# Pacing of the scatter-add DMAs that write expert outputs back to the output rows

A Trainium2 kernel in raw Bass, reviewed for correctness before it was run.

## The reference

~~~python
import numpy as np
import jax
import jax.numpy as jnp
def _softmax(x, axis=-1):
    return jax.nn.softmax(x, axis=axis)
def _gelu(x):
    return jax.nn.gelu(x, approximate=True)
def _silu(x):
    return jax.nn.silu(x)
def _sigmoid(x):
    return jax.nn.sigmoid(x)
def _layernorm(x, axis=-1, eps=1e-05):
    m = jnp.mean(x, axis=axis, keepdims=True)
    v = jnp.var(x, axis=axis, keepdims=True)
    return (x - m) / jnp.sqrt(v + eps)
def _scatter_add(tgt, idx, src, axis=0):
    return tgt.at[idx].add(src)
def _segment_sum(src, seg, n):
    return jax.ops.segment_sum(src, seg, n)
kernel_name = 'mk_xattn_ffn_d1_seqx_r8_8b2222'
def setup_inputs(seed: int=0):
    np.random.seed(seed)
    _w = jnp.asarray
    def _rec_inputs():
        import jax
        import jax.numpy as jnp
        _rk = jax.random.key(seed)
        x = -0.0003929 + 0.9999 * jax.random.normal(jax.random.fold_in(_rk, 1), (8, 128, 128), jnp.float32)
        _lenS = 128 - jax.random.randint(jax.random.fold_in(_rk, 7), (8,), 0, max(1, 128 // 4) + 1, jnp.int32)
        _lenS2 = 120 - jax.random.randint(jax.random.fold_in(_rk, 8), (8,), 0, max(1, 120 // 4) + 1, jnp.int32)
        _ctx_1024P = jax.random.normal(jax.random.fold_in(_rk, 11), (8, 16, 128), jnp.float32)
        _ctx_1024c = jax.random.dirichlet(jax.random.fold_in(_rk, 511), 0.3 * jnp.ones((16,), jnp.float32), (8, 120))
        _ctx_1024t = jnp.einsum('bsk,bkd->bsd', _ctx_1024c, _ctx_1024P)
        _ctx_1024t = _ctx_1024t * jax.lax.rsqrt(jnp.mean(jnp.square(_ctx_1024t)) + 1e-12) * 0.953939
        ctx_1024 = 2.81802e-05 + 1.00001 * (_ctx_1024t + 0.3 * jax.random.normal(jax.random.fold_in(_rk, 611), (8, 120, 128), jnp.float32))
        return (x, ctx_1024)
    x, ctx_1024 = _rec_inputs()
    def _L0_xattn_setup():
        import jax, jax.numpy as jnp
        import numpy as np
        key = jax.random.key(seed)
        ks = jax.random.split(key, 9)
        B, S, D = (8, 256, 128)
        Qd = Kd = Vd = 128
        s = 1.0 / np.sqrt(D)
        return {'query': jax.random.normal(ks[0], (B, S, D), jnp.float32), 'key': jax.random.normal(ks[1], (B, S, D), jnp.float32), 'value': jax.random.normal(ks[2], (B, S, D), jnp.float32), 'Wq': jax.random.normal(ks[3], (D, Qd), jnp.float32) * s, 'bq': jnp.zeros((Qd,), jnp.float32), 'Wk': jax.random.normal(ks[4], (D, Kd), jnp.float32) * s, 'bk': jnp.zeros((Kd,), jnp.float32), 'Wv': jax.random.normal(ks[5], (D, Vd), jnp.float32) * s, 'bv': jnp.zeros((Vd,), jnp.float32)}
    _L0_xattn_all = _L0_xattn_setup()
    _L0_xattn_in = {k: v for k, v in _L0_xattn_all.items() if k in ('Wq', 'bq', 'Wk', 'bk', 'Wv', 'bv')}
    del _L0_xattn_all
    def _L0_ffn_setup():
        import jax, jax.numpy as jnp
        import numpy as np
        NUM_EXPERTS = 8
        TOP_K = 2
        DIM = 128
        HIDDEN = 512
        B, S = (2, 128)
        key = jax.random.key(seed)
        k_x, k_g, k_1, k_2, k_3 = jax.random.split(key, 5)
        s_d = 1.0 / np.sqrt(DIM)
        s_h = 1.0 / np.sqrt(HIDDEN)
        return {'x': jax.random.normal(k_x, (B, S, DIM), dtype=jnp.float32), 'gate_w': jax.random.normal(k_g, (NUM_EXPERTS, DIM), dtype=jnp.float32) * s_d, 'w1': jax.random.normal(k_1, (NUM_EXPERTS, HIDDEN, DIM), dtype=jnp.float32) * s_d, 'w2': jax.random.normal(k_2, (NUM_EXPERTS, DIM, HIDDEN), dtype=jnp.float32) * s_h, 'w3': jax.random.normal(k_3, (NUM_EXPERTS, HIDDEN, DIM), dtype=jnp.float32) * s_d}
    _L0_ffn_all = _L0_ffn_setup()
    _L0_ffn_in = {k: v for k, v in _L0_ffn_all.items() if k in ('gate_w', 'w1', 'w2', 'w3')}
    del _L0_ffn_all
    return {'x': x, 'ctx_1024': ctx_1024, 'L0_xattn_Wq': _L0_xattn_in['Wq'], 'L0_xattn_bq': _L0_xattn_in['bq'], 'L0_xattn_Wk': _L0_xattn_in['Wk'], 'L0_xattn_bk': _L0_xattn_in['bk'], 'L0_xattn_Wv': _L0_xattn_in['Wv'], 'L0_xattn_bv': _L0_xattn_in['bv'], 'L0_ffn_gate_w': _L0_ffn_in['gate_w'], 'L0_ffn_w1': _L0_ffn_in['w1'], 'L0_ffn_w2': _L0_ffn_in['w2'], 'L0_ffn_w3': _L0_ffn_in['w3']}
def reference(x, ctx_1024, L0_xattn_Wq, L0_xattn_bq, L0_xattn_Wk, L0_xattn_bk, L0_xattn_Wv, L0_xattn_bv, L0_ffn_gate_w, L0_ffn_w1, L0_ffn_w2, L0_ffn_w3):
    import jax
    import jax.numpy as jnp
    def _L0_xattn_ref(query, key, value, Wq, bq, Wk, bk, Wv, bv):
        import jax, jax.numpy as jnp
        import numpy as np
        Q = jnp.einsum('bsd,de->bse', query, Wq) + bq
        K = jnp.einsum('bsd,de->bse', key, Wk) + bk
        V = jnp.einsum('bsd,de->bse', value, Wv) + bv
        scale = 1.0 / jnp.sqrt(jnp.asarray(K.shape[-1], Q.dtype))
        scores = jnp.einsum('bqe,bke->bqk', Q, K) * scale
        attn = jax.nn.softmax(scores, axis=-1)
        return jnp.einsum('bqk,bkv->bqv', attn, V)
    def _L0_ffn_ref(x, gate_w, w1, w2, w3):
        import jax, jax.numpy as jnp
        import numpy as np
        NUM_EXPERTS = 8
        TOP_K = 2
        DIM = 128
        HIDDEN = 512
        B, S = (2, 128)
        orig_shape = x.shape
        xt = x.reshape(-1, orig_shape[-1])
        scores = xt @ gate_w.T
        top_vals, top_idx = jax.lax.top_k(scores, TOP_K)
        top_w = jax.nn.softmax(top_vals, axis=-1)
        combine = jnp.einsum('tke,tk->te', jax.nn.one_hot(top_idx, NUM_EXPERTS, dtype=xt.dtype), top_w)
        h = jax.nn.silu(jnp.einsum('td,ehd->eth', xt, w1)) * jnp.einsum('td,ehd->eth', xt, w3)
        ye = jnp.einsum('eth,edh->etd', h, w2)
        y = jnp.einsum('te,etd->td', combine, ye)
        return y.reshape(orig_shape)
    x = x + _L0_xattn_ref(_layernorm(x, axis=-1), ctx_1024, ctx_1024, L0_xattn_Wq, L0_xattn_bq, L0_xattn_Wk, L0_xattn_bk, L0_xattn_Wv, L0_xattn_bv)
    x = x + _L0_ffn_ref(_layernorm(x, axis=-1), L0_ffn_gate_w, L0_ffn_w1, L0_ffn_w2, L0_ffn_w3)
    return x
_drawn_inputs = setup_inputs
def setup_inputs(seed=0):
    import zlib
    import numpy as np
    out = dict(_drawn_inputs(seed))
    spreads = {'L0_xattn_bq': (0.0, 0.1), 'L0_xattn_bk': (0.0, 0.1), 'L0_xattn_bv': (0.0, 0.1)}
    factors = {}
    for name, (base, spread) in spreads.items():
        noise = np.random.default_rng([zlib.crc32(name.encode()), seed]).standard_normal(out[name].shape)
        drawn = base * np.exp(spread * noise) if base else spread * noise
        out[name] = jnp.asarray(drawn.astype(out[name].dtype))
    for name, factor in factors.items():
        out[name] = (out[name] * factor).astype(out[name].dtype)
    return out
~~~

## The kernel before

This version passed the check below.

~~~python
from contextlib import ExitStack
import concourse.bass as bass
from concourse import mybir
F32 = mybir.dt.float32
BF16 = mybir.dt.bfloat16
I32 = mybir.dt.int32
U32 = mybir.dt.uint32
ALU = mybir.AluOpType
ACT = mybir.ActivationFunctionType
AX = mybir.AxisListType
P = 128
def build(nc, x, ctxT, small, bv, w1T, w3T, w2T, out):
    B, S, D = x.shape
    C = ctxT.shape[1] // B
    E = small.shape[1] - 3 * D - 2
    H = w1T.shape[1] // E
    HC = H // P
    assert S == P and D == P and E == 8 and 4 * P <= 512 and H == 512
    G, TG = 2, B // 2
    TOK = B * S
    K2 = 2
    NPAIR = K2 * B
    NT = K2 * TOK // P + E + 2
    EPS = 1e-5
    SCALE = float(D) ** -0.5
    DR = D + K2
    tok_rows = nc.dram_tensor("tok_rows", [TOK, DR], F32, kind="Internal").ap()
    with ExitStack() as ctx:
        def sb(name, shape, dt=F32):
            return ctx.enter_context(nc.sbuf_tensor(name, shape, dt))
        def sem(name):
            return ctx.enter_context(nc.semaphore(name))
        bank = [ctx.enter_context(nc.psum_tensor(f"bank{i}", [P, 512], F32)) for i in range(8)]
        x_sb = sb("x_sb", [P, B, D])
        ctxT_sb = sb("ctxT_sb", [P, B, C])
        small_sb = sb("small_sb", [P, 3 * D + E + 2])
        wq_sb, wk_sb, wv_sb = (small_sb[:, c * D:(c + 1) * D] for c in range(3))
        gwT_sb = small_sb[:, 3 * D:3 * D + E]
        bq_sb = small_sb[:, 3 * D + E:3 * D + E + 1]
        bk_sb = small_sb[:, 3 * D + E + 1:3 * D + E + 2]
        bv_sb = sb("bv_sb", [P, D])
        w1_sb = sb("w1_sb", [P, E * H])
        w3_sb = sb("w3_sb", [P, E * H])
        w2_sb = sb("w2_sb", [P, E * H])
        ident = sb("ident", [P, P])
        before = sb("before", [P, P], BF16)
        ones = sb("ones", [P, P], BF16)
        iota_lane = sb("iota_lane", [P, P], BF16)
        iota_tile = sb("iota_tile", [P, NT], I32)
        iota_step = sb("iota_step", [P, E], I32)
        lane_id = sb("lane_id", [P, 1])
        tile_id = sb("tile_id", [P, B])
        iota_raw = sb("iota_raw", [P, P + 1 + B + NT], I32)
        iota_tilef = sb("iota_tilef", [P, NT])
        spare_row = sb("spare_row", [P, 1])
        minus_half = sb("minus_half", [P, B])
        zeros8 = sb("zeros8", [P, E])
        zero_w = sb("zero_w", [P, P], BF16)
        warm = sb("warm", [P, 1])
        stats = sb("stats", [P, 2, B, 6])
        meanvar = sb("meanvar", [P, 2, B, 2])
        vareps = sb("vareps", [P, 2, B])
        rstd = sb("rstd", [P, 2, B])
        xb = sb("xb", [P, B, D])
        xn = sb("xn", [P, B, D])
        xnT = sb("xnT", [P, B, P])
        qT = sb("qT", [P, B, P])
        kT = sb("kT", [P, B, C])
        v_sb = sb("v_sb", [C, B, D])
        smax = sb("smax", [P, B])
        nmax = sb("nmax", [P, B])
        probs = sb("probs", [P, B, C])
        psums = sb("psums", [P, B])
        rsum = sb("rsum", [P, B])
        pT = sb("pT", [C, B, P])
        x1 = sb("x1", [P, B, D])
        tok = sb("tok", [P, B, DR])
        x2n = tok[:, :, 0:D]
        x2nT = sb("x2nT", [P, B, P])
        gate = sb("gate", [P, B, E])
        top = sb("top", [P, B, 8])
        topi = sb("topi", [P, B, 8], U32)
        vdiff = sb("vdiff", [P, B])
        vexp = sb("vexp", [P, B])
        vden = sb("vden", [P, B])
        oh = sb("oh", [P, K2, B, E])
        member = sb("member", [P, B + 1, E], BF16)
        pick = sb("pick", [P, K2, B, E])
        rankf = sb("rankf", [P, K2, B])
        ranki = sb("ranki", [P, K2, B], I32)
        rtile = sb("rtile", [P, K2, B], I32)
        slane = sb("slane", [P, K2, B])
        lane_oh = sb("lane_oh", [P, K2, B, P], BF16)
        over = sb("over", [P, E, E])
        ntile = sb("ntile", [P, E])
        tend = sb("tend", [P, E])
        tbase = sb("tbase", [P, E])
        pickt = sb("pickt", [P, K2, B, E])
        ptile = sb("ptile", [P, K2, B])
        stile = sb("stile", [P, K2, B])
        tile_oh = sb("tile_oh", [P, K2, B, 3, NT], BF16)
        passed = sb("passed", [P, NT, E])
        expf = sb("expf", [P, NT])
        expc = sb("expc", [P, NT])
        pack1 = sb("pack1", [P, NT // 2 - 1])
        expert3 = sb("expert3", [P, NT // 2 - 1], I32)
        tcount = sb("tcount", [P, 1], I32)
        npairs_less2 = sb("npairs_less2", [P, 1], I32)
        slot_id = sb("slot_id", [P, NT])
        second_w = sb("second_w", [P, NT])
        first_w = sb("first_w", [P, NT])
        empty = sb("empty", [P, NT])
        spare = sb("spare", [P, NT])
        gather_id = sb("gather_id", [P, NT], U32)
        add_id = sb("add_id", [P, NT], U32)
        gid = [sb(f"gid{p}", [P, 1], U32) for p in range(2)]
        aid = [sb(f"aid{p}", [P, 1], U32) for p in range(2)]
        xg = [sb(f"xg{p}", [P, DR]) for p in range(2)]
        wpart = [sb(f"wpart{p}", [P, 1]) for p in range(2)]
        wsel = [sb(f"wsel{p}", [P, 1]) for p in range(2)]
        xgT = [sb(f"xgT{p}", [P, P]) for p in range(2)]
        sil = [sb(f"sil{p}", [P, H]) for p in range(2)]
        hid = [sb(f"hid{p}", [P, H]) for p in range(2)]
        hidT = [sb(f"hidT{p}", [P, H]) for p in range(2)]
        y_sb = [sb(f"y_sb{p}", [P, D]) for p in range(2)]
        ps_turn, ps_q, ps_k, ps_v, ps_s, ps_pT, ps_av, ps_rank = bank
        ps_gate = [ps_q, ps_k]
        ps_rank = [ps_pT, ps_rank]
        ps_fill = ps_v
        ps_xT, ps_y, ps_hT = bank[0], bank[3], bank[6]
        ps_a, ps_b = [bank[1], bank[2]], [bank[4], bank[5]]
        s_x = [sem(f"s_x_in{g}") for g in range(G)]
        s_small, s_bv = sem("s_small"), sem("s_bv")
        s_ctx = sem("s_ctx")
        s_w1, s_w3, s_w2 = sem("s_w1"), sem("s_w3"), sem("s_w2")
        s_raw = sem("s_raw")
        s_const = sem("s_const")
        s_zero, s_warm = sem("s_zero"), sem("s_warm")
        s_stat, s_mv, s_eps, s_rstd, s_xb = (sem(n) for n in ("s_stat", "s_mv", "s_eps", "s_rstd", "s_xb"))
        s_xn, s_x2n = sem("s_xn"), sem("s_x2n")
        s_turn, s_xnT = sem("s_turn"), sem("s_xnT")
        s_q, s_qT, s_k, s_kT, s_v, s_vsb = (sem(n) for n in ("s_q", "s_qT", "s_k", "s_kT", "s_v", "s_vsb"))
        s_score, s_smax, s_nmax, s_probs, s_rsum = (
            sem(n) for n in ("s_score", "s_smax", "s_nmax", "s_probs", "s_rsum"))
        s_pTp, s_pT, s_av, s_x1 = (sem(n) for n in ("s_pTp", "s_pT", "s_av", "s_x1"))
        s_turn2, s_x2nT, s_gate = sem("s_turn2"), sem("s_x2nT"), sem("s_gate")
        s_stored, s_rows = sem("s_stored"), sem("s_rows")
        s_vd, s_ve, s_pw = sem("s_vd"), sem("s_ve"), sem("s_pw")
        s_mem, s_rank, s_route = sem("s_mem"), sem("s_rank"), sem("s_route")
        s_lane, s_tile, s_fill, s_tab, s_ids, s_slot = (
            sem(n) for n in ("s_lane", "s_tile", "s_fill", "s_tab", "s_ids", "s_slot"))
        s_ready = sem("s_ready")
        s_gid, s_aid, s_gat = sem("s_gid"), sem("s_aid"), [sem(f"s_gat{p}") for p in range(2)]
        s_xT, s_xgT, s_a, s_b, s_sil, s_hid, s_hT, s_hidT, s_y, s_ysb, s_add = (
            sem(n) for n in ("s_xT", "s_xgT", "s_a", "s_b", "s_sil", "s_hid", "s_hT", "s_hidT",
                             "s_y", "s_ysb", "s_add"))
        s_wpart, s_wsel = sem("s_wpart"), sem("s_wsel")
        def grp(t, g):
            return t[:, g * TG:(g + 1) * TG]
        def pairs_of(eng):
            eng.wait_ge(s_tab, 1)
            return eng.value_load(npairs_less2[0:1, 0:1], min_val=TOK * K2 // P // 2 - 2,
                                  max_val=(NT - 2) // 2 - 2) + 2
        block = ctx.enter_context(nc.Block())
        @block.sync
        def _(sp):
            xv = x.rearrange("b s d -> s b d")
            cv = ctxT.rearrange("d (b c) -> d b c", b=B)
            sp.dma_start(grp(x_sb, 0), grp(xv, 0)).then_inc(s_x[0], 16)
            sp.dma_start(small_sb[:, :], small).then_inc(s_small, 16)
            sp.dma_start(ctxT_sb[:, :, :], cv).then_inc(s_ctx, 16)
            sp.dma_start(grp(x_sb, 1), grp(xv, 1)).then_inc(s_x[1], 16)
            sp.dma_start(bv_sb[:, :], bv.rearrange("(o d) -> o d", o=1).broadcast_to([P, D])).then_inc(s_bv, 16)
            half = E * H // 2
            for w_sb, w, s_w in ((w1_sb, w1T, s_w1), (w3_sb, w3T, s_w3), (w2_sb, w2T, s_w2)):
                for c in range(2):
                    sp.dma_start(w_sb[:, c * half:(c + 1) * half], w[:, c * half:(c + 1) * half]).then_inc(s_w, 16)
            rows = tok_rows.rearrange("(b s) d -> s b d", s=S)
            base_rows = out[0:TOK, :].rearrange("(b s) d -> s b d", s=S)
            for g in range(G):
                sp.wait_ge(s_x1, (g + 1) * TG)
                sp.dma_start(grp(base_rows, g), grp(x1, g)).then_inc(s_stored, 16)
            sp.dma_start(out[TOK:TOK + P, :], x1[:, 0, :]).then_inc(s_stored, 16)
            sp.wait_ge(s_x2n, B)
            sp.wait_ge(s_pw, 3)
            sp.dma_start(rows, tok[:, :, :]).then_inc(s_rows, 16)
            sp.wait_ge(s_stored, 48)
            sp.wait_ge(s_rows, 16)
        @block.gpsimd
        def _(pool):
            nc.gpsimd.memset(ident[:, :], 0.0).then_inc(s_raw, 1)
            nc.gpsimd.memset(before[:, :], 1.0).then_inc(s_raw, 1)
            nc.gpsimd.memset(ones[:, :], 1.0).then_inc(s_const, 1)
            nc.gpsimd.memset(minus_half[:, :], -0.5).then_inc(s_const, 1)
            nc.gpsimd.memset(zero_w[:, :], 0.0).then_inc(s_const, 1)
            pool.wait_ge(s_raw, 2)
            nc.gpsimd.affine_select(out=ident[:, :], in_=ident[:, :], compare_op=ALU.not_equal, fill=1.0,
                                    base=0, pattern=[[-1, P]], channel_multiplier=1).then_inc(s_const, 1)
            nc.gpsimd.affine_select(out=before[:, :], in_=before[:, :], compare_op=ALU.is_gt, fill=0.0,
                                    base=0, pattern=[[1, P]], channel_multiplier=-1).then_inc(s_const, 1)
            def rsqrt(n, g):
                k = n * G + g
                pool.wait_ge(s_const, 5)
                pool.wait_ge(s_eps, k + 1)
                nc.gpsimd.tensor_tensor(grp(rstd[:, n], g), grp(vareps[:, n], g), minus_half[:, 0:TG],
                                        ALU.pow).then_inc(s_rstd, 1)
            rsqrt(0, 0)
            for at, n, pattern, b, m in ((0, P, [[1, P]], 0, 0), (P, 1, [[0, 1]], 0, 1),
                                         (P + 1, B, [[P, B]], P, 0), (P + 1 + B, NT, [[1, NT]], 0, 0)):
                nc.gpsimd.iota(iota_raw[:, at:at + n], pattern=pattern, base=b,
                               channel_multiplier=m).then_inc(s_raw, 1)
            for t, pattern, b, m in ((iota_tile, [[1, NT]], 0, 0), (iota_step, [[P, E]], 0, 0)):
                nc.gpsimd.iota(t[:, :], pattern=pattern, base=b, channel_multiplier=m).then_inc(s_const, 1)
            rsqrt(0, 1)
            pool.wait_ge(s_raw, 6)
            for t, at in ((iota_lane, 0), (lane_id, P), (tile_id, P + 1), (iota_tilef, P + 1 + B)):
                nc.gpsimd.tensor_copy(t[:, :], iota_raw[:, at:at + t.shape[1]]).then_inc(s_const, 1)
            nc.gpsimd.tensor_scalar(spare_row[:, :], iota_raw[:, P:P + 1], float(TOK + P), None,
                                    ALU.add).then_inc(s_const, 1)
            pool.wait_ge(s_bv, 16)
            for g in range(G):
                pool.wait_ge(s_x[g], 16)
                nc.gpsimd.tensor_tensor(grp(xb, g), grp(x_sb, g), bv_sb[:, :].unsqueeze(1).broadcast_to([P, TG, D]),
                                        ALU.add).then_inc(s_xb, 1)
            rsqrt(1, 0)
            rsqrt(1, 1)
            def gather(p, ids):
                pool.wait_ge(s_rows, 16)
                nc.gpsimd.indirect_dma_start(
                    xg[p][:, :], None, tok_rows[:, :],
                    bass.IndirectOffsetOnAxis(ap=ids, axis=0)).then_inc(s_gat[p], 16)
            pool.wait_ge(s_ids, 1)
            for p in range(2):
                gather(p, gather_id[:, p:p + 1])
            def add_tile(i, p, free=True):
                pool.wait_ge(s_ids, 2)
                if free:
                    pool.wait_ge(s_add, 16 * i)
                nc.gpsimd.tensor_copy(aid[p][:, :], add_id[:, bass.ds(i, 1)]).then_inc(s_aid, 1)
                pool.wait_ge(s_ysb, i + 1)
                pool.wait_ge(s_aid, i + 1)
                pool.sem_inc(s_ready, 1)
                nc.gpsimd.indirect_dma_start(
                    out[:, :], bass.IndirectOffsetOnAxis(ap=aid[p][:, 0:1], axis=0), y_sb[p][:, :], None,
                    compute_op=ALU.add).then_inc(s_add, 16)
            def gather_next(i, p, gathers):
                pool.wait_ge(s_gat[p], gathers)
                nc.gpsimd.tensor_copy(gid[p][:, :], gather_id[:, bass.ds(i, 1)]).then_inc(s_gid, 1)
                pool.wait_ge(s_xT, i - 1)
                pool.wait_ge(s_wsel, i - 1)
                pool.wait_ge(s_gid, i - 1)
                pool.sem_inc(s_ready, 1)
                gather(p, gid[p][:, :])
            n = pairs_of(pool)
            gather_next(2, 0, 16)
            gather_next(3, 1, 16)
            pool.wait_ge(s_stored, 48)
            add_tile(0, 0, False)
            with pool.Fori(1, n - 1) as j:
                gather_next(2 * j + 2, 0, 16 * j + 16)
                add_tile(2 * j - 1, 1)
                gather_next(2 * j + 3, 1, 16 * j + 16)
                add_tile(2 * j, 0)
            add_tile(2 * n - 3, 1)
            add_tile(2 * n - 2, 0)
            add_tile(2 * n - 1, 1)
            pool.wait_ge(s_add, 32 * n)
        @block.scalar
        def _(act):
            def copy_kT(g):
                act.wait_ge(s_k, g + 1)
                nc.scalar.activation(grp(kT, g), ps_k[:, 0:TG * C], ACT.Identity,
                                     bias=bk_sb[:, 0:1]).then_inc(s_kT, 1)
            def copy_v(g):
                act.wait_ge(s_v, g + 1)
                nc.scalar.activation(grp(v_sb, g), ps_v[0:C, :], ACT.Copy).then_inc(s_vsb, 1)
            def copy_xnT(g):
                act.wait_ge(s_turn, g + 1)
                nc.scalar.activation(grp(xnT, g), ps_turn[:, :], ACT.Copy).then_inc(s_xnT, 1)
            def copy_qT(g):
                act.wait_ge(s_q, g + 1)
                nc.scalar.activation(grp(qT, g), ps_q[:, :], ACT.Identity,
                                     bias=bq_sb[:, 0:1]).then_inc(s_qT, 1)
            def softmax(g):
                act.wait_ge(s_nmax, g + 1)
                for t in range(g * TG, (g + 1) * TG):
                    k = t % TG
                    ins = nc.scalar.activation(probs[:, t, :], ps_s[:, k * C:(k + 1) * C], ACT.Exp,
                                               bias=nmax[:, t:t + 1], scale=SCALE,
                                               accum_out=psums[:, t:t + 1])
                    ins.then_inc(s_probs, 1)
            def copy_pT(g):
                act.wait_ge(s_pTp, g + 1)
                nc.scalar.activation(grp(pT, g), ps_pT[0:C, :], ACT.Copy).then_inc(s_pT, 1)
            def copy_x2nT(g):
                act.wait_ge(s_turn2, g + 1)
                nc.scalar.activation(grp(x2nT, g), ps_turn[:, :], ACT.Copy).then_inc(s_x2nT, 1)
            act.wait_ge(s_zero, 2)
            nc.scalar.activation(warm[:, :], zeros8[:, 0:1], ACT.Exp).then_inc(s_warm, 1)
            act.wait_ge(s_small, 16)
            copy_kT(0)
            copy_v(0)
            copy_xnT(0)
            copy_qT(0)
            copy_kT(1)
            copy_xnT(1)
            softmax(0)
            copy_pT(0)
            copy_qT(1)
            copy_v(1)
            softmax(1)
            copy_pT(1)
            copy_x2nT(0)
            copy_x2nT(1)
            act.wait_ge(s_vd, 1)
            nc.scalar.activation(vexp[:, :], vdiff[:, :], ACT.Exp).then_inc(s_ve, 1)
            act.wait_ge(s_warm, 1)
            nc.scalar.activation(warm[:, :], zeros8[:, 0:1], ACT.Silu).then_inc(s_warm, 1)
            def silu(i, q, free):
                act.wait_ge(s_a, i + 1)
                if free:
                    act.wait_ge(s_hid, i - 1)
                nc.scalar.activation(sil[q][:, :], ps_a[q][:, :], ACT.Silu).then_inc(s_sil, 1)
            def copy_hidT(i, p, free):
                act.wait_ge(s_hT, i + 1)
                if free:
                    act.wait_ge(s_y, i - 1)
                nc.scalar.activation(hidT[p][:, :], ps_hT[:, :], ACT.Copy).then_inc(s_hidT, 1)
            n = pairs_of(act)
            silu(0, 0, False)
            copy_hidT(0, 0, False)
            silu(1, 1, False)
            copy_hidT(1, 1, False)
            silu(2, 0, True)
            with act.Fori(1, n - 1) as j:
                for p in range(2):
                    copy_hidT(2 * j + p, p, True)
                    silu(2 * j + p + 1, 1 - p, True)
            copy_hidT(2 * n - 2, 0, True)
            silu(2 * n - 1, 1, True)
            copy_hidT(2 * n - 1, 1, True)
        @block.vector
        def _(dve):
            dve_ = nc.vector
            dve_.memset(member[:, B, :], 0.0).then_inc(s_zero, 1)
            dve_.memset(zeros8[:, :], 0.0).then_inc(s_zero, 1)
            def norm_stats(n, g, src):
                k = n * G + g
                for t in range(g * TG, (g + 1) * TG):
                    if n:
                        dve.wait_ge(s_x1, t + 1)
                    ins = dve_.bn_stats(stats[:, n, t, :], src[:, t, :])
                ins.then_inc(s_stat, 1)
                dve.wait_ge(s_stat, k + 1)
                for t in range(g * TG, (g + 1) * TG):
                    ins = dve_.bn_aggr(meanvar[:, n, t, :], stats[:, n, t, :])
                ins.then_inc(s_mv, 1)
                dve.wait_ge(s_mv, k + 1)
                dve_.tensor_scalar(grp(vareps[:, n], g), grp(meanvar[:, n], g)[:, :, 1], EPS, None,
                                   ALU.add).then_inc(s_eps, 1)
            def normalise(n, g, src, dst, s_done):
                dve.wait_ge(s_rstd, n * G + g + 1)
                for t in range(g * TG, (g + 1) * TG):
                    dve_.tensor_scalar(dst[:, t, :], src[:, t, :], meanvar[:, n, t, 0:1],
                                       rstd[:, n, t:t + 1], ALU.subtract, ALU.mult).then_inc(s_done, 1)
            def row_max(g):
                dve.wait_ge(s_score, g + 1)
                dve_.tensor_reduce(grp(smax, g), ps_s[:, 0:TG * C].rearrange("p (t c) -> p t c", t=TG),
                                   AX.X, ALU.max).then_inc(s_smax, 1)
                dve.wait_ge(s_smax, g + 1)
                dve_.tensor_scalar(grp(nmax, g), grp(smax, g), -SCALE, None, ALU.mult).then_inc(s_nmax, 1)
            def row_sum(g):
                dve.wait_ge(s_probs, (g + 1) * TG)
                dve_.reciprocal(grp(rsum, g), grp(psums, g)).then_inc(s_rsum, 1)
            def residual(g):
                dve.wait_ge(s_rsum, g + 1)
                dve.wait_ge(s_av, g + 1)
                dve.wait_ge(s_xb, g + 1)
                for t in range(g * TG, (g + 1) * TG):
                    k = t % TG
                    ins = dve_.scalar_tensor_tensor(out=x1[:, t, :], in0=ps_av[:, k * D:(k + 1) * D],
                                                    scalar=rsum[:, t:t + 1], in1=xb[:, t, :],
                                                    op0=ALU.mult, op1=ALU.add)
                    ins.then_inc(s_x1, 1)
            route = [0]
            def link(ins):
                route[0] += 1
                ins.then_inc(s_route, 1)
                dve.wait_ge(s_route, route[0])
            def of(t, g):
                return t[:, :, g * TG:(g + 1) * TG]
            def top_two(g):
                dve.wait_ge(s_gate, g + 1)
                link(dve_.tensor_copy(grp(gate, g), ps_gate[g][:, 0:TG * E].rearrange("p (t e) -> p t e", t=TG)))
                for t in range(g * TG, (g + 1) * TG):
                    ins = dve_.max(top[:, t, :], gate[:, t, :])
                link(ins)
                for t in range(g * TG, (g + 1) * TG):
                    ins = dve_.max_index(topi[:, t, :], top[:, t, :], gate[:, t, :])
                link(ins)
                link(dve_.tensor_tensor(
                    of(oh, g), iota_tile[:, 0:E].unsqueeze(1).unsqueeze(1).broadcast_to([P, K2, TG, E]),
                    grp(topi, g)[:, :, 0:K2].rearrange("p t c -> p c t").unsqueeze(3).broadcast_to([P, K2, TG, E]),
                    ALU.is_equal))
                dve_.tensor_tensor(grp(member, g), grp(oh[:, 0], g), grp(oh[:, 1], g), ALU.add).then_inc(s_mem, 1)
            def ranks_of(g):
                dve.wait_ge(s_rank, g + 1)
                r = ps_rank[g][:, 0:TG * E].rearrange("p (t e) -> p t e", t=TG)
                for c in range(K2):
                    ins = dve_.tensor_tensor(grp(pick[:, c], g), r, grp(oh[:, c], g), ALU.mult)
                link(ins)
                link(dve_.tensor_reduce(of(rankf, g), of(pick, g), AX.X, ALU.add))
                link(dve_.tensor_copy(of(ranki, g), of(rankf, g)))
                link(dve_.tensor_scalar(of(rtile, g), of(ranki, g), 7, None, ALU.arith_shift_right))
                link(dve_.scalar_tensor_tensor(out=of(slane, g), in0=of(rtile, g), scalar=float(-P),
                                               in1=of(rankf, g), op0=ALU.mult, op1=ALU.add))
            def lanes_of(g):
                for c in range(K2):
                    for t in range(g * TG, (g + 1) * TG):
                        dve_.tensor_scalar(lane_oh[:, c, t, :], iota_lane[:, :], slane[:, c, t:t + 1], None,
                                           ALU.is_equal).then_inc(s_lane, 1)
            dve.wait_ge(s_x[0], 16)
            norm_stats(0, 0, x_sb)
            dve.wait_ge(s_x[1], 16)
            normalise(0, 0, x_sb, xn, s_xn)
            norm_stats(0, 1, x_sb)
            normalise(0, 1, x_sb, xn, s_xn)
            row_max(0)
            row_max(1)
            row_sum(0)
            residual(0)
            norm_stats(1, 0, x1)
            row_sum(1)
            normalise(1, 0, x1, x2n, s_x2n)
            residual(1)
            norm_stats(1, 1, x1)
            normalise(1, 1, x1, x2n, s_x2n)
            dve.wait_ge(s_const, 12)
            top_two(0)
            ranks_of(0)
            lanes_of(0)
            top_two(1)
            dve_.tensor_tensor(vdiff[:, :], top[:, :, 1], top[:, :, 0], ALU.subtract).then_inc(s_vd, 1)
            dve.wait_ge(s_ve, 1)
            dve_.tensor_scalar(vden[:, :], vexp[:, :], 1.0, None, ALU.add).then_inc(s_pw, 1)
            dve.wait_ge(s_pw, 1)
            dve_.reciprocal(tok[:, :, D], vden[:, :]).then_inc(s_pw, 1)
            dve.wait_ge(s_pw, 2)
            dve_.tensor_tensor(tok[:, :, D + 1], vexp[:, :], tok[:, :, D], ALU.mult).then_inc(s_pw, 1)
            ranks_of(1)
            count = ps_rank[1][:, TG * E:(TG + 1) * E]
            link(dve_.tensor_tensor(over[:, :, :], count.unsqueeze(2).broadcast_to([P, E, E]),
                                    iota_step[:, :].unsqueeze(1).broadcast_to([P, E, E]), ALU.is_gt))
            link(dve_.tensor_reduce(ntile[:, :], over[:, :, :], AX.X, ALU.add))
            link(dve_.tensor_tensor_scan(tend[:, :], ntile[:, :], zeros8[:, :], 0.0, ALU.add, ALU.add))
            link(dve_.tensor_tensor(tbase[:, :], tend[:, :], ntile[:, :], ALU.subtract))
            link(dve_.tensor_tensor(pickt[:, :, :, :].rearrange("p c t e -> p (c t) e"),
                                    oh[:, :, :, :].rearrange("p c t e -> p (c t) e"),
                                    tbase[:, :].unsqueeze(1).broadcast_to([P, NPAIR, E]), ALU.mult))
            link(dve_.tensor_reduce(ptile[:, :, :], pickt[:, :, :, :], AX.X, ALU.add))
            link(dve_.tensor_tensor(stile[:, :, :], ptile[:, :, :], rtile[:, :, :], ALU.add))
            for c in range(K2):
                link(dve_.tensor_tensor(tile_oh[:, c, :, 2, :], iota_tilef[:, :].unsqueeze(1).broadcast_to([P, B, NT]),
                                        stile[:, c].unsqueeze(2).broadcast_to([P, B, NT]), ALU.is_equal))
                dve_.tensor_scalar(tile_oh[:, c, :, 0, :], tile_oh[:, c, :, 2, :], lane_id[:, 0:1], None, ALU.mult)
                dve_.tensor_tensor(tile_oh[:, c, :, 1, :], tile_oh[:, c, :, 2, :],
                                   tile_id[:, :].unsqueeze(2).broadcast_to([P, B, NT]),
                                   ALU.mult).then_inc(s_tile, 1)
            lanes_of(1)
            dve.wait_ge(s_fill, 1)
            dve_.tensor_scalar(gather_id[:, :], ps_fill[:, 0:NT], float(-P), 0.0, ALU.add, ALU.max).then_inc(s_ids, 1)
            link(dve_.tensor_scalar(tcount[:, :], tend[:, E - 1:E], -3.0, None, ALU.add))
            dve_.tensor_scalar(npairs_less2[:, :], tcount[:, :], 1, None, ALU.arith_shift_right).then_inc(s_tab, 1)
            link(dve_.tensor_tensor(passed[:, :, :], tend[:, :].unsqueeze(1).broadcast_to([P, NT, E]),
                                    iota_tile[:, :].unsqueeze(2).broadcast_to([P, NT, E]), ALU.is_le))
            link(dve_.tensor_reduce(expf[:, :], passed[:, :, :], AX.X, ALU.add))
            link(dve_.tensor_scalar(expc[:, :], expf[:, :], float(E - 1), None, ALU.min))
            link(dve_.scalar_tensor_tensor(out=pack1[:, :], in0=expc[:, 2:NT:2], scalar=float(E),
                                           in1=expc[:, 1:NT - 1:2], op0=ALU.mult, op1=ALU.add))
            dve_.scalar_tensor_tensor(out=expert3[:, :], in0=pack1[:, :], scalar=float(E),
                                      in1=expc[:, 0:NT - 2:2], op0=ALU.mult, op1=ALU.add).then_inc(s_tab, 1)
            dve_.tensor_copy(second_w[:, :], ps_fill[:, NT:2 * NT]).then_inc(s_slot, 1)
            link(dve_.tensor_scalar(empty[:, :], ps_fill[:, 0:NT], 0.0, None, ALU.is_equal))
            dve.wait_ge(s_slot, 1)
            dve_.tensor_scalar(first_w[:, :], second_w[:, :], -1.0, 1.0, ALU.mult, ALU.add).then_inc(s_slot, 1)
            link(dve_.tensor_scalar(spare[:, :], empty[:, :], spare_row[:, 0:1], None, ALU.mult))
            link(dve_.scalar_tensor_tensor(out=slot_id[:, :], in0=ps_fill[:, 0:NT], scalar=float(-P),
                                           in1=spare[:, :], op0=ALU.add, op1=ALU.add))
            dve_.tensor_copy(add_id[:, :], slot_id[:, :]).then_inc(s_ids, 1)
            dve.wait_ge(s_slot, 2)
            def copy_xT(i, p, free):
                dve.wait_ge(s_xT, i + 1)
                if free:
                    dve.wait_ge(s_b, i - 1)
                dve_.tensor_copy(xgT[p][:, :], ps_xT[:, 0:P]).then_inc(s_xgT, 1)
            def pick_weight(i, p, free):
                dve.wait_ge(s_xT, i + 1)
                if free:
                    dve.wait_ge(s_ysb, i - 1)
                dve_.tensor_scalar(wpart[p][:, :], second_w[:, bass.ds(i, 1)], xg[p][:, D + 1:D + 2], None,
                                   ALU.mult).then_inc(s_wpart, 1)
                dve.wait_ge(s_wpart, i + 1)
                dve_.scalar_tensor_tensor(out=wsel[p][:, :], in0=first_w[:, bass.ds(i, 1)],
                                          scalar=xg[p][:, D:D + 1], in1=wpart[p][:, :],
                                          op0=ALU.mult, op1=ALU.add).then_inc(s_wsel, 1)
            def gate_mul(i, p, free):
                dve.wait_ge(s_sil, i + 1)
                dve.wait_ge(s_b, i + 1)
                if free:
                    dve.wait_ge(s_hT, i - 1)
                dve_.tensor_tensor(hid[p][:, :], ps_b[p][:, :], sil[p][:, :], ALU.mult).then_inc(s_hid, 1)
            def weigh(i, p, free):
                dve.wait_ge(s_y, i + 1)
                if free:
                    dve.wait_ge(s_add, 16 * i - 16)
                dve.wait_ge(s_wsel, i + 1)
                dve_.tensor_scalar(y_sb[p][:, :], ps_y[:, 0:D], wsel[p][:, 0:1], None,
                                   ALU.mult).then_inc(s_ysb, 1)
            n = pairs_of(dve)
            copy_xT(0, 0, False)
            pick_weight(0, 0, False)
            copy_xT(1, 1, False)
            pick_weight(1, 1, False)
            gate_mul(0, 0, False)
            copy_xT(2, 0, True)
            gate_mul(1, 1, False)
            weigh(0, 0, False)
            pick_weight(2, 0, True)
            copy_xT(3, 1, True)
            gate_mul(2, 0, True)
            weigh(1, 1, False)
            pick_weight(3, 1, True)
            with dve.Fori(1, n - 1) as j:
                for p in range(2):
                    i = 2 * j + p
                    copy_xT(i + 2, p, True)
                    gate_mul(i + 1, 1 - p, True)
                    weigh(i, p, True)
                    pick_weight(i + 2, p, True)
            gate_mul(2 * n - 1, 1, True)
            weigh(2 * n - 2, 0, True)
            weigh(2 * n - 1, 1, True)
        @block.tensor
        def _(pe):
            mm = nc.tensor.matmul
            def keys(g):
                if g:
                    pe.wait_ge(s_kT, g)
                mm(ps_k[:, 0:TG * C], wk_sb, grp(ctxT_sb, g), start=True, stop=True).then_inc(s_k, 1)
            def values(g):
                if g:
                    pe.wait_ge(s_vsb, g)
                for t in range(g * TG, (g + 1) * TG):
                    k = t % TG
                    last = mm(ps_v[0:C, k * D:(k + 1) * D], ctxT_sb[:, t, :], wv_sb, start=True, stop=True)
                last.then_inc(s_v, 1)
            def turn(g, src, s_src, s_free, s_done):
                if s_free is not None:
                    pe.wait_ge(*s_free)
                for t in range(g * TG, (g + 1) * TG):
                    k = t % TG
                    pe.wait_ge(s_src, t + 1)
                    last = nc.tensor.transpose(ps_turn[:, k * P:(k + 1) * P], src[:, t, :], ident[:, :])
                last.then_inc(s_done, 1)
            def queries(g):
                pe.wait_ge(s_xnT, g + 1)
                if g:
                    pe.wait_ge(s_qT, g)
                mm(ps_q[:, :], wq_sb, grp(xnT, g), start=True, stop=True).then_inc(s_q, 1)
            def scores(g):
                pe.wait_ge(s_qT, g + 1)
                pe.wait_ge(s_kT, g + 1)
                if g:
                    pe.wait_ge(s_probs, g * TG)
                for t in range(g * TG, (g + 1) * TG):
                    k = t % TG
                    last = mm(ps_s[:, k * C:(k + 1) * C], qT[:, t, :], kT[:, t, :], start=True, stop=True)
                last.then_inc(s_score, 1)
            def turn_probs(g):
                if g:
                    pe.wait_ge(s_pT, g)
                for t in range(g * TG, (g + 1) * TG):
                    k = t % TG
                    pe.wait_ge(s_probs, t + 1)
                    last = nc.tensor.transpose(ps_pT[0:C, k * P:(k + 1) * P], probs[:, t, :], ident[:, :])
                last.then_inc(s_pTp, 1)
            def attend(g):
                pe.wait_ge(s_pT, g + 1)
                pe.wait_ge(s_vsb, g + 1)
                if g:
                    pe.wait_ge(s_x1, g * TG)
                for t in range(g * TG, (g + 1) * TG):
                    k = t % TG
                    last = mm(ps_av[:, k * D:(k + 1) * D], pT[:, t, :], v_sb[:, t, :], start=True, stop=True)
                last.then_inc(s_av, 1)
            def gates(g):
                pe.wait_ge(s_x2nT, g + 1)
                for t in range(g * TG, (g + 1) * TG):
                    k = t % TG
                    last = mm(ps_gate[g][:, k * E:(k + 1) * E], x2nT[:, t, :], gwT_sb, start=True, stop=True)
                last.then_inc(s_gate, 1)
            def count_before(g):
                pe.wait_ge(s_mem, g + 1)
                nb, lo = TG + g, g * TG
                tiles = TG * G if g else TG - 1
                r = ps_rank[g][:, 0:nb * E].rearrange("p (b e) -> p b e", b=nb)
                mm(r, before[:, :], member[:, lo:lo + nb, :], start=True, stop=False)
                for t in range(tiles):
                    later = max(t + 1 - lo, 0)
                    last = mm(r[:, later:, :], ones[:, :],
                              member[:, t, :].unsqueeze(1).broadcast_to([P, nb - later, E]),
                              start=False, stop=(t == tiles - 1))
                last.then_inc(s_rank, 1)
            pe.wait_ge(s_const, 5)
            pe.wait_ge(s_small, 16)
            pe.wait_ge(s_ctx, 16)
            keys(0)
            values(0)
            turn(0, xn, s_xn, None, s_turn)
            queries(0)
            keys(1)
            turn(1, xn, s_xn, (s_xnT, 1), s_turn)
            scores(0)
            queries(1)
            values(1)
            turn_probs(0)
            scores(1)
            attend(0)
            turn_probs(1)
            attend(1)
            turn(0, x2n, s_x2n, (s_xnT, 2), s_turn2)
            gates(0)
            pe.wait_ge(s_zero, 1)
            pe.wait_ge(s_pT, 2)
            count_before(0)
            turn(1, x2n, s_x2n, (s_x2nT, 1), s_turn2)
            gates(1)
            count_before(1)
            pe.wait_ge(s_vsb, 2)
            order = [(c, g * TG + k) for g in range(G) for c in range(K2) for k in range(TG)]
            for k, (c, t) in enumerate(order):
                pe.wait_ge(s_tile, c + 1)
                pe.wait_ge(s_lane, k + 1)
                if k == 0:
                    mm(ps_fill[:, 0:2 * NT], zero_w[:, :], tile_oh[:, c, t, 0:2].rearrange("p a t -> p (a t)"),
                       start=True, stop=False)
                mm(ps_fill[:, 0:NT], lane_oh[:, c, t, :], tile_oh[:, c, t, 0, :], start=False, stop=False)
                last = mm(ps_fill[:, 0:(1 + c) * NT], lane_oh[:, c, t, :],
                          tile_oh[:, c, t, 1:2 + c].rearrange("p a t -> p (a t)"),
                          start=False, stop=(k == NPAIR - 1))
            last.then_inc(s_fill, 1)
            def turn_tokens(i, gathers, p, free=True):
                pe.wait_ge(s_gat[p], gathers)
                if free:
                    pe.wait_ge(s_xgT, i)
                nc.tensor.transpose(ps_xT[:, 0:P], xg[p][:, 0:D], ident[:, :]).then_inc(s_xT, 1)
            def first(i, e, p, free):
                pe.wait_ge(s_xgT, i + 1)
                if free:
                    pe.wait_ge(s_sil, i - 1)
                mm(ps_a[p][:, :], xgT[p][:, :], w1_sb[:, bass.ds(e * H, H)], start=True, stop=True)\
                    .then_inc(s_a, 1)
            def second(i, e, p, free):
                if free:
                    pe.wait_ge(s_hid, i - 1)
                mm(ps_b[p][:, :], xgT[p][:, :], w3_sb[:, bass.ds(e * H, H)], start=True, stop=True)\
                    .then_inc(s_b, 1)
            def turn_hidden(i, p, free=True):
                pe.wait_ge(s_hid, i + 1)
                if free:
                    pe.wait_ge(s_hidT, i)
                for c in range(HC):
                    last = nc.tensor.transpose(ps_hT[:, c * P:(c + 1) * P], hid[p][:, c * P:(c + 1) * P], ident[:, :])
                last.then_inc(s_hT, 1)
            def third(i, e, p, free=True):
                pe.wait_ge(s_hidT, i + 1)
                if free:
                    pe.wait_ge(s_ysb, i)
                for c in range(HC):
                    last = mm(ps_y[:, 0:D], hidT[p][:, c * P:(c + 1) * P], w2_sb[:, bass.ds(e * H + c * D, D)],
                              start=(c == 0), stop=(c == HC - 1))
                last.then_inc(s_y, 1)
            def experts_of(j):
                w = pe.value_load(expert3[0:1, bass.ds(j, 1)], min_val=0, max_val=E ** 3 - 1)
                return w % E, (w // E) % E, w // (E * E)
            n = pairs_of(pe)
            turn_tokens(0, 16, 0, False)
            turn_tokens(1, 16, 1)
            pe.wait_ge(s_w1, 32)
            pe.wait_ge(s_w3, 32)
            pe.wait_ge(s_w2, 32)
            pe.wait_ge(s_tab, 2)
            e0 = experts_of(0)[0]
            first(0, e0, 0, False)
            second(0, e0, 0, False)
            def pair(j, free):
                e = experts_of(j)
                for p in range(2):
                    i = 2 * j + p
                    first(i + 1, e[p + 1], 1 - p, free or p)
                    turn_hidden(i, p, free or p)
                    turn_tokens(i + 2, 16 * j + 32, p)
                    second(i + 1, e[p + 1], 1 - p, free or p)
                    third(i, e[p], p, free or p)
            pair(0, False)
            with pe.Fori(1, n - 1) as j:
                pair(j, True)
            i = 2 * n - 2
            e = experts_of(n - 1)
            first(i + 1, e[1], 1, True)
            turn_hidden(i, 0)
            second(i + 1, e[1], 1, True)
            third(i, e[0], 0)
            turn_hidden(i + 1, 1)
            third(i + 1, e[1], 1)
def kernel(**inputs):
    import numpy as np
    import concourse.bacc as bacc
    from concourse.bass_utils import run_bass_kernel_spmd
    E, H, D = inputs["L0_ffn_w1"].shape
    P = 128
    arrays = {
        "x": inputs["x"],
        "ctxT": np.transpose(inputs["ctx_1024"], (2, 0, 1)).reshape(D, -1),
        "small": np.concatenate([inputs["L0_xattn_Wq"], inputs["L0_xattn_Wk"], inputs["L0_xattn_Wv"],
                                 np.transpose(inputs["L0_ffn_gate_w"]),
                                 inputs["L0_xattn_bq"][:, None], inputs["L0_xattn_bk"][:, None]], axis=1),
        "bv": inputs["L0_xattn_bv"],
        "w1T": np.transpose(inputs["L0_ffn_w1"], (2, 0, 1)).reshape(D, E * H),
        "w3T": np.transpose(inputs["L0_ffn_w3"], (2, 0, 1)).reshape(D, E * H),
        "w2T": np.transpose(np.reshape(inputs["L0_ffn_w2"], (E, D, H // P, P)), (3, 0, 2, 1)).reshape(P, E * H),
    }
    nc = bacc.Bacc("TRN2", target_bir_lowering=False, num_devices=1)
    feeds, args = {}, []
    for name, a in arrays.items():
        a = np.ascontiguousarray(a)
        feeds[f"in_{name}"] = a
        args.append(nc.dram_tensor(f"in_{name}", a.shape, mybir.dt.from_np(a.dtype), kind="ExternalInput").ap())
    tokens = inputs["x"].shape[0] * inputs["x"].shape[1]
    res = nc.dram_tensor("out_rows", (tokens + P, D), F32, kind="ExternalOutput").ap()
    build(nc, *args, res)
    r = run_bass_kernel_spmd(nc, [feeds], core_ids=[0])
    return r.results[0]["out_rows"][:tokens].reshape(inputs["x"].shape)
~~~

## The change

Each expert tile ends in an indirect DMA that adds its 128 weighted rows onto `out`, with the row ids staged in `aid[p]`. The change lets the Pool queue prepare and issue tile i's add once the add of tile i-2, the previous user of buffer parity p, has completed. Two adds can then overlap, so the fixed DMA completion latency no longer sits between consecutive tiles. The threshold now matches the one `weigh` already uses before it rewrites `y_sb[p]`.

~~~diff
--- before.py
+++ after.py
@@ -234,9 +234,9 @@
                 gather(p, gather_id[:, p:p + 1])
             def add_tile(i, p, free=True):
                 pool.wait_ge(s_ids, 2)
                 if free:
-                    pool.wait_ge(s_add, 16 * i)
+                    pool.wait_ge(s_add, 16 * i - 16)
                 nc.gpsimd.tensor_copy(aid[p][:, :], add_id[:, bass.ds(i, 1)]).then_inc(s_aid, 1)
                 pool.wait_ge(s_ysb, i + 1)
                 pool.wait_ge(s_aid, i + 1)
                 pool.sem_inc(s_ready, 1)
~~~

## The check

The check is the build for the chip, then a run in the instruction-level simulator with its race detector on. The run must end, and the outputs must be finite and agree with the reference within bounds. The ways it can end:

A. it passes
B. a data race: two accesses to the same memory (SBUF, PSUM or DRAM) that nothing orders, a PSUM bank conflict among them
C. a semaphore race: a wait that different increments can meet, or an increment or clear that is not ordered with a wait and can change what the wait sees
D. deadlock or hang: instructions wait on each other for ever, whether the build finds the cycle, the simulator stops, or the run times out
E. NaN or inf turns up in an output or on the way
F. wrong values: finite, but they differ from the reference by more than the check allows
G. a read of memory that was never written or still holds another tile's data, or an access out of bounds
H. the build refuses the kernel: no space, an operand or instruction that the hardware rules do not allow, or a check of the builder such as low-precision accumulation
I. the chip stops the program with an error

## The review, before the run

**What the wait did before.** With `pool.wait_ge(s_add, 16 * i)`, add i was issued only after adds 0..i-1 had all completed. That one line protected three things: the reuse of `aid[p]`, the read-modify-write of `out`, and the meaning of every partial wait on `s_add`. With `16 * i - 16`, add i needs only a count of 16(i-1).

**`out` in DRAM (least trusted).**
- `add_tile(0, 0, False)` issues add 0 with no `s_add` wait.
- In the first trip, j=1, `add_tile(2 * j - 1, 1)` is tile 1, and its wait is `s_add >= 0`, which is already met.
- The other waits on Pool's path from add 0 to add 1 are `s_gat`, `s_gid`, `s_xT >= 3`, `s_wsel >= 3`, `s_rows`, `s_ids`, `s_ysb >= 2` and `s_aid >= 2`.
- `s_wsel >= 3` follows `pick_weight(2)`, which needs `s_ysb >= 1`. `s_ysb >= 2` comes from `weigh(1, 1, False)`, which skips its `s_add` wait.
- None of these follows the completion of add 0, so adds 0 and 1 are unordered. The same holds for i-1 and i on every trip and in the tail.

Both DMAs name `out[:, :]` with `compute_op=ALU.add`. The Trainium skill page "DMA: Bandwidth & Descriptors" says an accumulate reads its destination and writes it later with nothing holding the bytes, and that sharing a queue gives no order.

**Can the rows really coincide?** Two tiles of one expert hold distinct tokens. At an expert boundary a token can be in the last tile of expert e and the first tile of e+1. Ranks follow token order. With 250 tokens on e and 200 on e+1, the last tile of e starts near token 524 and the first tile of e+1 ends near token 655. About 130 tokens lie in both ranges, and a few of them would pick both experts. Empty slots also map to `TOK + lane`, so a partial tile followed by an all-empty last tile meets there. A detector that takes the whole destination pattern conflicts at once, at add 1. One that resolves rows could conflict later.

**`s_add` counts.** `add_tile(2)` waits for 16 while adds 0 and 1 may both be in flight, each adding 16 to the same semaphore. Completions of add 1 can help meet a wait meant for add 0. The kernel avoids this elsewhere with `s_gat[p]` per parity and with full-total waits on `s_stored` and the weight semaphores. This is a second fault. Add 1's memory access precedes its increment, so the data conflict probably shows first.

**`aid[p]` and `y_sb[p]`.** Tile i reuses the buffer of i-2, and 16(i-1) is the right count if adds complete in order. That assumption is no longer enforced, so both reuses inherit the ambiguity.

**Checked and found safe.**
- The base rows are stored before add 0 by `pool.wait_ge(s_stored, 48)`.
- Gathers have their own semaphores, and `gid[p]` is rewritten only after `s_gat[p]`.
- `s_aid` and `s_ysb` rise once per tile, and waits for i+1 match.
- The final `pool.wait_ge(s_add, 32 * n)` equals 16 × 2n adds.
- No deadlock: the change only lowers a threshold, and its smallest value is 0.
- Build: same instructions, shapes and dtypes, with only one register expression changed.
- No PSUM bank, uninitialised read or numeric expression is affected.
- Values would probably come out right in a simulator that applies adds one after another, so a mismatch is unlikely to be the first symptom.

**Chances.** A 0.12, B 0.48, C 0.31, D 0.01, E 0.01, F 0.04, G 0.01, H 0.01, I 0.01.

Forecast: B.

## The result

The version failed with a semaphore race.

~~~text
SemaphoreRace: Pool (I-1431) waits for semaphore $168 s_add >= 16, which can be met by Pool (I-161) (incremented it to 16) and also by Pool (I-209) (incremented it to 32): on hardware the wait may pass after either.
~~~

## The repair

A later version passed the same check. Against the failing version:

~~~diff
--- before.py
+++ after.py
@@ -102,10 +102,10 @@
         passed = sb("passed", [P, NT, E])
         expf = sb("expf", [P, NT])
         expc = sb("expc", [P, NT])
-        pack1 = sb("pack1", [P, NT // 2 - 1])
-        expert3 = sb("expert3", [P, NT // 2 - 1], I32)
+        pack2 = sb("pack2", [P, NT // 2])
+        expert4 = sb("expert4", [P, NT // 2 - 1], I32)
         tcount = sb("tcount", [P, 1], I32)
-        npairs_less2 = sb("npairs_less2", [P, 1], I32)
+        npairs_less3 = sb("npairs_less3", [P, 1], I32)
         slot_id = sb("slot_id", [P, NT])
         second_w = sb("second_w", [P, NT])
         first_w = sb("first_w", [P, NT])
@@ -113,11 +113,11 @@
         spare = sb("spare", [P, NT])
         gather_id = sb("gather_id", [P, NT], U32)
         add_id = sb("add_id", [P, NT], U32)
+        wpart = sb("wpart", [P, NT])
+        slot_w = sb("slot_w", [P, NT])
         gid = [sb(f"gid{p}", [P, 1], U32) for p in range(2)]
         aid = [sb(f"aid{p}", [P, 1], U32) for p in range(2)]
         xg = [sb(f"xg{p}", [P, DR]) for p in range(2)]
-        wpart = [sb(f"wpart{p}", [P, 1]) for p in range(2)]
-        wsel = [sb(f"wsel{p}", [P, 1]) for p in range(2)]
         xgT = [sb(f"xgT{p}", [P, P]) for p in range(2)]
         sil = [sb(f"sil{p}", [P, H]) for p in range(2)]
         hid = [sb(f"hid{p}", [P, H]) for p in range(2)]
@@ -159,8 +159,8 @@
             return t[:, g * TG:(g + 1) * TG]
         def pairs_of(eng):
             eng.wait_ge(s_tab, 1)
-            return eng.value_load(npairs_less2[0:1, 0:1], min_val=TOK * K2 // P // 2 - 2,
-                                  max_val=(NT - 2) // 2 - 2) + 2
+            return eng.value_load(npairs_less3[0:1, 0:1], min_val=TOK * K2 // P // 2 - 3,
+                                  max_val=(NT - 2) // 2 - 3) + 3
         block = ctx.enter_context(nc.Block())
         @block.sync
         def _(sp):
@@ -235,7 +235,7 @@
             def add_tile(i, p, free=True):
                 pool.wait_ge(s_ids, 2)
                 if free:
-                    pool.wait_ge(s_add, 16 * i - 16)
+                    pool.wait_ge(s_add, 16 * i)
                 nc.gpsimd.tensor_copy(aid[p][:, :], add_id[:, bass.ds(i, 1)]).then_inc(s_aid, 1)
                 pool.wait_ge(s_ysb, i + 1)
                 pool.wait_ge(s_aid, i + 1)
@@ -255,12 +255,16 @@
             gather_next(2, 0, 16)
             gather_next(3, 1, 16)
             pool.wait_ge(s_stored, 48)
+            gather_next(4, 0, 32)
             add_tile(0, 0, False)
-            with pool.Fori(1, n - 1) as j:
-                gather_next(2 * j + 2, 0, 16 * j + 16)
+            with pool.Fori(1, n - 2) as j:
+                gather_next(2 * j + 3, 1, 16 * j + 16)
                 add_tile(2 * j - 1, 1)
-                gather_next(2 * j + 3, 1, 16 * j + 16)
+                gather_next(2 * j + 4, 0, 16 * j + 32)
                 add_tile(2 * j, 0)
+            gather_next(2 * n - 1, 1, 16 * n - 16)
+            add_tile(2 * n - 5, 1)
+            add_tile(2 * n - 4, 0)
             add_tile(2 * n - 3, 1)
             add_tile(2 * n - 2, 0)
             add_tile(2 * n - 1, 1)
@@ -469,16 +473,16 @@
             lanes_of(1)
             dve.wait_ge(s_fill, 1)
             dve_.tensor_scalar(gather_id[:, :], ps_fill[:, 0:NT], float(-P), 0.0, ALU.add, ALU.max).then_inc(s_ids, 1)
-            link(dve_.tensor_scalar(tcount[:, :], tend[:, E - 1:E], -3.0, None, ALU.add))
-            dve_.tensor_scalar(npairs_less2[:, :], tcount[:, :], 1, None, ALU.arith_shift_right).then_inc(s_tab, 1)
+            link(dve_.tensor_scalar(tcount[:, :], tend[:, E - 1:E], -5.0, None, ALU.add))
+            dve_.tensor_scalar(npairs_less3[:, :], tcount[:, :], 1, None, ALU.arith_shift_right).then_inc(s_tab, 1)
             link(dve_.tensor_tensor(passed[:, :, :], tend[:, :].unsqueeze(1).broadcast_to([P, NT, E]),
                                     iota_tile[:, :].unsqueeze(2).broadcast_to([P, NT, E]), ALU.is_le))
             link(dve_.tensor_reduce(expf[:, :], passed[:, :, :], AX.X, ALU.add))
             link(dve_.tensor_scalar(expc[:, :], expf[:, :], float(E - 1), None, ALU.min))
-            link(dve_.scalar_tensor_tensor(out=pack1[:, :], in0=expc[:, 2:NT:2], scalar=float(E),
-                                           in1=expc[:, 1:NT - 1:2], op0=ALU.mult, op1=ALU.add))
-            dve_.scalar_tensor_tensor(out=expert3[:, :], in0=pack1[:, :], scalar=float(E),
-                                      in1=expc[:, 0:NT - 2:2], op0=ALU.mult, op1=ALU.add).then_inc(s_tab, 1)
+            link(dve_.scalar_tensor_tensor(out=pack2[:, :], in0=expc[:, 1:NT:2], scalar=float(E),
+                                           in1=expc[:, 0:NT:2], op0=ALU.mult, op1=ALU.add))
+            dve_.scalar_tensor_tensor(out=expert4[:, :], in0=pack2[:, 1:NT // 2], scalar=float(E * E),
+                                      in1=pack2[:, 0:NT // 2 - 1], op0=ALU.mult, op1=ALU.add).then_inc(s_tab, 1)
             dve_.tensor_copy(second_w[:, :], ps_fill[:, NT:2 * NT]).then_inc(s_slot, 1)
             link(dve_.tensor_scalar(empty[:, :], ps_fill[:, 0:NT], 0.0, None, ALU.is_equal))
             dve.wait_ge(s_slot, 1)
@@ -493,15 +497,13 @@
                 if free:
                     dve.wait_ge(s_b, i - 1)
                 dve_.tensor_copy(xgT[p][:, :], ps_xT[:, 0:P]).then_inc(s_xgT, 1)
-            def pick_weight(i, p, free):
+            def pick_weight(i, p):
                 dve.wait_ge(s_xT, i + 1)
-                if free:
-                    dve.wait_ge(s_ysb, i - 1)
-                dve_.tensor_scalar(wpart[p][:, :], second_w[:, bass.ds(i, 1)], xg[p][:, D + 1:D + 2], None,
+                dve_.tensor_scalar(wpart[:, bass.ds(i, 1)], second_w[:, bass.ds(i, 1)], xg[p][:, D + 1:D + 2], None,
                                    ALU.mult).then_inc(s_wpart, 1)
                 dve.wait_ge(s_wpart, i + 1)
-                dve_.scalar_tensor_tensor(out=wsel[p][:, :], in0=first_w[:, bass.ds(i, 1)],
-                                          scalar=xg[p][:, D:D + 1], in1=wpart[p][:, :],
+                dve_.scalar_tensor_tensor(out=slot_w[:, bass.ds(i, 1)], in0=first_w[:, bass.ds(i, 1)],
+                                          scalar=xg[p][:, D:D + 1], in1=wpart[:, bass.ds(i, 1)],
                                           op0=ALU.mult, op1=ALU.add).then_inc(s_wsel, 1)
             def gate_mul(i, p, free):
                 dve.wait_ge(s_sil, i + 1)
@@ -514,29 +516,29 @@
                 if free:
                     dve.wait_ge(s_add, 16 * i - 16)
                 dve.wait_ge(s_wsel, i + 1)
-                dve_.tensor_scalar(y_sb[p][:, :], ps_y[:, 0:D], wsel[p][:, 0:1], None,
+                dve_.tensor_scalar(y_sb[p][:, :], ps_y[:, 0:D], slot_w[:, bass.ds(i, 1)], None,
                                    ALU.mult).then_inc(s_ysb, 1)
             n = pairs_of(dve)
             copy_xT(0, 0, False)
-            pick_weight(0, 0, False)
+            pick_weight(0, 0)
             copy_xT(1, 1, False)
-            pick_weight(1, 1, False)
+            pick_weight(1, 1)
             gate_mul(0, 0, False)
             copy_xT(2, 0, True)
+            pick_weight(2, 0)
             gate_mul(1, 1, False)
             weigh(0, 0, False)
-            pick_weight(2, 0, True)
             copy_xT(3, 1, True)
+            pick_weight(3, 1)
             gate_mul(2, 0, True)
             weigh(1, 1, False)
-            pick_weight(3, 1, True)
             with dve.Fori(1, n - 1) as j:
                 for p in range(2):
                     i = 2 * j + p
                     copy_xT(i + 2, p, True)
+                    pick_weight(i + 2, p)
                     gate_mul(i + 1, 1 - p, True)
                     weigh(i, p, True)
-                    pick_weight(i + 2, p, True)
             gate_mul(2 * n - 1, 1, True)
             weigh(2 * n - 2, 0, True)
             weigh(2 * n - 1, 1, True)
@@ -681,8 +683,17 @@
                               start=(c == 0), stop=(c == HC - 1))
                 last.then_inc(s_y, 1)
             def experts_of(j):
-                w = pe.value_load(expert3[0:1, bass.ds(j, 1)], min_val=0, max_val=E ** 3 - 1)
-                return w % E, (w // E) % E, w // (E * E)
+                w = pe.value_load(expert4[0:1, bass.ds(j, 1)], min_val=0, max_val=E ** 4 - 1)
+                return [w % E, (w // E) % E, (w // E ** 2) % E, w // E ** 3]
+            def pair(j, e, free=True, gathered=True):
+                for p in range(2):
+                    i = 2 * j + p
+                    third(i, e[p], p, free or p)
+                    first(i + 2, e[p + 2], p, True)
+                    turn_hidden(i + 1, 1 - p)
+                    if gathered or p == 0:
+                        turn_tokens(i + 3, 16 * (j + 2 + p), 1 - p)
+                    second(i + 2, e[p + 2], p, True)
             n = pairs_of(pe)
             turn_tokens(0, 16, 0, False)
             turn_tokens(1, 16, 1)
@@ -690,29 +701,21 @@
             pe.wait_ge(s_w3, 32)
             pe.wait_ge(s_w2, 32)
             pe.wait_ge(s_tab, 2)
-            e0 = experts_of(0)[0]
-            first(0, e0, 0, False)
-            second(0, e0, 0, False)
-            def pair(j, free):
-                e = experts_of(j)
-                for p in range(2):
-                    i = 2 * j + p
-                    first(i + 1, e[p + 1], 1 - p, free or p)
-                    turn_hidden(i, p, free or p)
-                    turn_tokens(i + 2, 16 * j + 32, p)
-                    second(i + 1, e[p + 1], 1 - p, free or p)
-                    third(i, e[p], p, free or p)
-            pair(0, False)
-            with pe.Fori(1, n - 1) as j:
-                pair(j, True)
-            i = 2 * n - 2
-            e = experts_of(n - 1)
-            first(i + 1, e[1], 1, True)
-            turn_hidden(i, 0)
-            second(i + 1, e[1], 1, True)
-            third(i, e[0], 0)
-            turn_hidden(i + 1, 1)
-            third(i + 1, e[1], 1)
+            e = experts_of(0)
+            first(0, e[0], 0, False)
+            second(0, e[0], 0, False)
+            first(1, e[1], 1, False)
+            turn_hidden(0, 0, False)
+            turn_tokens(2, 32, 0)
+            second(1, e[1], 1, False)
+            pair(0, e, free=False)
+            with pe.Fori(1, n - 2) as j:
+                pair(j, experts_of(j))
+            e = experts_of(n - 2)
+            pair(n - 2, e, gathered=False)
+            third(2 * n - 2, e[2], 0)
+            turn_hidden(2 * n - 1, 1)
+            third(2 * n - 1, e[3], 1)
 def kernel(**inputs):
     import numpy as np
     import concourse.bacc as bacc
~~~

## Why

The changed line is `pool.wait_ge(s_add, 16 * i - 16)` in `add_tile`. `s_add` is raised in one place only, by 16 for each `indirect_dma_start` in `add_tile`, whatever the buffer parity `p`.

**Which wait the tool names.** It names a Pool wait for 16.
- Pool waits on `s_add` only in `add_tile` and in the last line, `pool.wait_ge(s_add, 32 * n)`.
- 16i - 16 = 16 gives i = 2, which is `add_tile(2 * j, 0)` at j = 1. The tail tiles have larger numbers, because n is at least 1024 · 2 / 128 / 2 = 8.

**Which increments can meet it.** In Pool's code order:
- `add_tile(0, 0, False)` comes first and has no `s_add` wait.
- `add_tile(2 * j - 1, 1)` at j = 1 is tile 1. Its wait is for 16 · 1 - 16 = 0, which never blocks.
- The other waits between add 0 and tile 1's add (`s_gat`, `s_gid`, `s_xT`, `s_wsel`, `s_rows`, `s_ids`, `s_ysb`, `s_aid`) do not depend on add 0 having completed.

Adds 0 and 1 can therefore be in flight together when Pool reaches tile 2's wait. In this run they took `s_add` to 16 and then to 32, the two values printed for I-161 and I-209. The wait means "add 0 is done", but increments of add 1 can satisfy it too. That is the message.

**Why the old threshold was sound.** With `16 * i`, add i is issued only after all i earlier adds have completed. When Pool waits for 16 before tile 1, only add 0 has been issued.

The unchanged `dve.wait_ge(s_add, 16 * i - 16)` in `weigh` uses the same number as the edited line. It passed earlier because Pool's full-total wait put the increments in order. The edit removed that order, so by reading the code `weigh`'s wait is exposed as well; the tool printed only the Pool wait.

**The repair.** The line that removes the fault is `pool.wait_ge(s_add, 16 * i)`. The kernel before differs from the failing one in this line alone and passed, so the line is sufficient.

It is a cure. Adds again run one at a time, so every partial count on `s_add` has one meaning, and two accumulating DMAs into `out` can no longer overlap.

The rest of the repair diff does not touch the fault:
- the wider expert packing in `expert4` and `pack2`;
- `npairs_less3` and the new loop bounds;
- the per-tile columns `slot_w` and `wpart`;
- the earlier `gather_next` calls and the reordered `pair` on the tensor engine.

These rearrange the pipeline around adds that are still serial.

**An alternative, not run.** One add semaphore per parity, as `s_gat[p]` has, would let the reuse waits on `aid[p]` and `y_sb[p]` name one add each. It would not order adds i-1 and i on `out`.

**Not settled.** The evidence does not show whether the detector would also have reported a data race on `out`, nor how finely it compares indirect destinations. It does not show why the Pool wait was reported rather than the one in `weigh`.

## On a chip

Yes, by the Trainium skill page "DMA: Bandwidth & Descriptors": with two DMAs in flight on one semaphore, the later one's per-engine increments can fill the count, so in the tail `weigh(2 * n - 2, 0, True)` could rewrite `y_sb[0]` while add 2n - 4 still reads it. The same page says overlapping accumulates to the same bytes can lose an addition, which could happen where adjacent tiles of two experts share a token. No chip run is shown.

## The review in hindsight

The review found the cause and described this exact race: "Completions of add 1 can help meet a wait meant for add 0." It gave C 0.31 and chose B at 0.48.

The step that went wrong is "Add 1's memory access precedes its increment, so the data conflict probably shows first." It assumed that adds 0 and 1 conflict in memory, which holds if the detector takes the whole of `out[:, :]` as each add's destination, or if the two tiles share a row.

The review's own row analysis pointed the other way. Two tiles of one expert hold distinct tokens, and tiles 0 and 1 both belong to expert 0 whenever it has more than 128 tokens; the mean is 2048 / 8 = 256 pairs. The first likely row overlap is then at a later expert boundary.

In `add_tile`, tile 2's `s_add` wait stands before its `tensor_copy` and its DMA. An ambiguous count there precedes, in Pool's order, any conflict on `out` that the add of tile 2 or a later add could cause, and it does not depend on which rows the tiles hold.

The closing of deadlock, of build faults and of the final `32 * n` wait was sound.

## What to carry to other kernels

When a wait on a shared DMA semaphore is lowered from the total issued so far to a smaller count, list every DMA that may then be in flight on that semaphore; a partial count no longer says which of them finished. Check the other engines' waits on that semaphore too, since a threshold that looks the same may be sound only because the wait being relaxed kept the increments in order. If DMAs must overlap and a wait takes less than their full total, give each in-flight slot its own semaphore, and order accumulates into the same bytes separately.
